# A change to a kernel

A Trainium2 kernel in Tile. Each change is traced through the code before it is run; then its result is given, and at the end why.

## The inputs

The reference program's inputs, by name, type and shape:

~~~text
x: float32 [4, 512, 256]
ctx_2048: float32 [4, 1024, 512]
mask_S_fk1: float32 [512]
mask_S_fk0: float32 [512]
L0_xattn_Wq: float32 [256, 1024]
L0_xattn_Wk: float32 [512, 1024]
L0_xattn_Wv: float32 [512, 1024]
L0_xattn_Wo: float32 [1024, 256]
L0_xattn_bo: float32 [256]
L0_xattn_token_indices_A: int32 [2]
L0_xattn_token_indices_B: int32 [2]
L1_xattn_wq: float32 [256, 256]
L1_xattn_wk: float32 [512, 64]
L1_xattn_wv: float32 [512, 64]
L1_xattn_wo: float32 [256, 256]
L1_xattn_norm_w: float32 [256]
L2_xattn_Wq: float32 [256, 1024]
L2_xattn_Wk: float32 [512, 1024]
L2_xattn_Wv: float32 [512, 1024]
L2_xattn_Wo: float32 [1024, 256]
L2_xattn_bo: float32 [256]
L2_xattn_token_indices_A: int32 [2]
L2_xattn_token_indices_B: int32 [2]
L3_xattn_Wq: float32 [256, 1024]
L3_xattn_Wk: float32 [512, 1024]
L3_xattn_Wv: float32 [512, 1024]
L3_xattn_Wo: float32 [1024, 256]
L3_xattn_bo: float32 [256]
L3_xattn_token_indices_A: int32 [2]
L3_xattn_token_indices_B: int32 [2]
~~~

## The kernel

This version passes the check below.

~~~python
from contextlib import ExitStack
import concourse.bass as bass
import concourse.tile as tile
from concourse import mybir
from concourse.masks import make_identity
from concourse._compat import with_exitstack
FP = mybir.dt.float32
I32 = mybir.dt.int32
AF = mybir.ActivationFunctionType
ALU = mybir.AluOpType
AX = mybir.AxisListType
PSUM = bass.MemoryType.PSUM
P = 128
B, S, C = 4, 512, 256
T, CT = 1024, 512
NI = S // P
NT = T // P
KC = C // P
KT = CT // P
EPS = 1e-5
SUPPRESS = 20.0
BIG = 3.0e38
class Group:
    def __init__(self, **kw):
        self.__dict__.update(kw)
@with_exitstack
def kernel_body(ctx: ExitStack, tc: tile.TileContext, a: dict, out: bass.AP):
    nc = tc.nc
    def pool(name, bufs, **kw):
        return ctx.enter_context(tc.tile_pool(name=name, bufs=bufs, **kw))
    const = pool("const", 1)
    state = pool("state", 2)
    weights = pool("weights", 2)
    proj = pool("proj", 2)
    probs = pool("probs", 6)
    probs_t = pool("probs_t", 4)
    stage = pool("stage", 2)
    small = pool("small", 8)
    ps_s = pool("ps_s", 2, space=PSUM)
    ps_m = pool("ps_m", 3, space=PSUM)
    ps_o = pool("ps_o", 1, space=PSUM)
    ident = const.tile([P, P], FP, tag="ident", name="ident")
    make_identity(nc, ident)
    ones = const.tile([P, P], FP, tag="ones", name="ones")
    nc.vector.memset(ones, 1.0)
    eps = const.tile([P, 1], FP, tag="eps", name="eps")
    nc.vector.memset(eps, EPS)
    def psum_m(name):
        return ps_m.tile([P, 512], FP, tag="m", name=name)
    ctx_t = [const.tile([P, KT, T], FP, tag=f"ctx{b}", name=f"ctx{b}") for b in range(B)]
    xs = {}
    def new_state(l, b):
        xs[l, b] = state.tile([P, KC, S], FP, tag=f"x{b}", name=f"x_{l}_{b}")
        return xs[l, b]
    def load_x(b):
        raw = probs.tile([P, NI, C], FP, tag="p", name=f"xraw{b}")
        nc.sync.dma_start(out=raw, in_=a["x"][b].rearrange("(i p) c -> p i c", p=P))
        x = new_state(0, b)
        for kc in range(KC):
            m = psum_m(f"xt_{b}_{kc}")
            for i in range(NI):
                nc.tensor.transpose(m[:, i * P : (i + 1) * P], raw[:, i, kc * P : (kc + 1) * P], ident)
            nc.vector.tensor_copy(x[:, kc, :], m)
    def load_ctx(b):
        for t in range(NT):
            raw = stage.tile([P, CT], FP, tag="raw", name=f"craw_{b}_{t}")
            nc.sync.dma_start(out=raw, in_=a["ctx_2048"][b, t * P : (t + 1) * P, :])
            m = psum_m(f"ct_{b}_{t}")
            for k in range(KT):
                nc.tensor.transpose(m[:, k * P : (k + 1) * P], raw[:, k * P : (k + 1) * P], ident)
            copy = nc.scalar.copy if t % 2 else nc.vector.tensor_copy
            copy(ctx_t[b][:, :, t * P : (t + 1) * P], m.rearrange("p (k q) -> p k q", q=P))
    def load_pair_weights(l, p):
        cols = slice(p * P, (p + 1) * P)
        w = {}
        for n, kk in (("q", KC), ("k", KT), ("v", KT)):
            w[n] = weights.tile([P, kk, P], FP, tag=f"w{n}", name=f"w{n}_{l}_{p}")
            nc.sync.dma_start(
                out=w[n], in_=a[f"L{l}_xattn_W{n}"][:, cols].rearrange("(k p) c -> p k c", p=P)
            )
        w["o"] = weights.tile([P, C], FP, tag="wo", name=f"wo_{l}_{p}")
        nc.sync.dma_start(out=w["o"], in_=a[f"L{l}_xattn_Wo"][cols, :])
        return w
    gq = {}
    def load_gq_weights():
        wq = const.tile([P, 4, KC, 4, 32], FP, tag="gwq", name="gwq")
        wo = const.tile([P, 4, C], FP, tag="gwo", name="gwo")
        nc.gpsimd.memset(wq, 0.0)
        nc.gpsimd.memset(wo, 0.0)
        raw = stage.tile([P, KC, 4, 4, 16], FP, tag="raw", name="gwq_raw")
        nc.sync.dma_start(
            out=raw.rearrange("p k g r d -> p k (g r d)"),
            in_=a["L1_xattn_wq"].rearrange("(k p) c -> p k c", p=P),
        )
        for r in range(4):
            for k in range(KC):
                nc.gpsimd.tensor_copy(wq[:, r, k, :, 0:16], raw[:, k, :, r, :])
        gq["q"] = wq
        for g in range(4):
            nc.sync.dma_start(
                out=wo[32 * g : 32 * g + 16, :, :],
                in_=a["L1_xattn_wo"][64 * g : 64 * (g + 1), :].rearrange("(r d) c -> d r c", d=16),
            )
        gq["o"] = wo
        for n in "kv":
            w = weights.tile([P, KT, 4, 32], FP, tag=f"w{n}", name=f"gw{n}")
            nc.gpsimd.memset(w, 0.0)
            raw = stage.tile([P, KT, 4, 16], FP, tag="raw", name=f"gw{n}_raw")
            nc.sync.dma_start(
                out=raw.rearrange("p k g d -> p k (g d)"),
                in_=a[f"L1_xattn_w{n}"].rearrange("(k p) c -> p k c", p=P),
            )
            for k in range(KT):
                nc.gpsimd.tensor_copy(w[:, k, :, 0:16], raw[:, k, :, :])
            gq[n] = w.rearrange("p k g d -> p k (g d)")
    masks = const.tile([P, 2, NI], FP, tag="masks", name="masks")
    def load_masks():
        for j, n in enumerate(("mask_S_fk1", "mask_S_fk0")):
            nc.sync.dma_start(out=masks[:, j, :], in_=a[n].rearrange("(i p) -> p i", p=P))
        nc.vector.tensor_scalar(masks, masks, 1.0, SUPPRESS, ALU.subtract, ALU.mult)
    def make_bias(l):
        idx_i = small.tile([P, 4], I32, tag="idx_i", name=f"idx_i{l}", bufs=1)
        for j, n in enumerate("AB"):
            nc.sync.dma_start(
                out=idx_i[:, 2 * j : 2 * j + 2],
                in_=a[f"L{l}_xattn_token_indices_{n}"].partition_broadcast(P),
            )
        idx = small.tile([P, 4], FP, tag="idx", name=f"idx{l}", bufs=1)
        wrap = small.tile([P, 4], FP, tag="wrap", name=f"wrap{l}", bufs=1)
        nc.vector.tensor_copy(idx, idx_i)
        nc.vector.tensor_scalar(wrap, idx, 0.0, float(T), ALU.is_lt, ALU.mult)
        nc.vector.tensor_tensor(idx, idx, wrap, ALU.add)
        key = probs.tile([P, T], FP, tag="p", name=f"key{l}")
        nc.gpsimd.iota(
            key, pattern=[[1, T]], base=0, channel_multiplier=0, allow_small_or_imprecise_dtypes=True
        )
        at = []
        for j in range(2):
            t = probs.tile([P, T], FP, tag="p", name=f"at{l}_{j}")
            nc.vector.tensor_scalar(t, key, idx[:, 2 * j : 2 * j + 1], None, ALU.is_equal)
            nc.vector.scalar_tensor_tensor(
                t, key, idx[:, 2 * j + 1 : 2 * j + 2], t, ALU.is_equal, ALU.max
            )
            at.append(t)
        nc.vector.scalar_tensor_tensor(at[0], at[1], 0.5, at[0], ALU.is_lt, ALU.mult)
        bias = const.tile([P, NI, T], FP, tag="bias", name=f"bias{l}")
        for i in range(NI):
            nc.vector.tensor_scalar(bias[:, i, :], at[0], masks[:, 0, i : i + 1], None, ALU.mult)
            nc.vector.scalar_tensor_tensor(
                bias[:, i, :], at[1], masks[:, 1, i : i + 1], bias[:, i, :], ALU.mult, ALU.add
            )
        return bias
    def load_column(name, tag):
        t = small.tile([P, KC], FP, tag=tag, name=tag + name, bufs=2)
        nc.sync.dma_start(out=t, in_=a[name].rearrange("(k p) -> p k", p=P))
        return t
    def project_k(g, w, b):
        kt = proj.tile([P, T], FP, tag="kt", name=f"kt_{g}")
        for n in range(2):
            m = psum_m(f"k_{g}_{n}")
            for k in range(KT):
                nc.tensor.matmul(
                    m, lhsT=w[:, k, :], rhs=ctx_t[b][:, k, n * 512 : (n + 1) * 512],
                    start=(k == 0), stop=(k == KT - 1),
                )
            nc.scalar.copy(kt[:, n * 512 : (n + 1) * 512], m)
        return kt
    def project_v(g, w, b):
        v = proj.tile([P, NT, P], FP, tag="v", name=f"v_{g}")
        for n in range(2):
            m = psum_m(f"v_{g}_{n}")
            for t in range(4):
                for k in range(KT):
                    nc.tensor.matmul(
                        m[:, t * P : (t + 1) * P],
                        lhsT=ctx_t[b][:, k, (4 * n + t) * P : (4 * n + t + 1) * P], rhs=w[:, k, :],
                        start=(k == 0), stop=(k == KT - 1),
                    )
            nc.scalar.copy(v[:, 4 * n : 4 * n + 4, :], m.rearrange("p (t q) -> p t q", q=P))
        return v
    def project_q(g, w, x, scale):
        qt = proj.tile([P, S], FP, tag="qt", name=f"qt_{g}")
        m = psum_m(f"q_{g}")
        for k in range(KC):
            nc.tensor.matmul(m, lhsT=w[:, k, :], rhs=x[:, k, :], start=(k == 0), stop=(k == KC - 1))
        nc.vector.tensor_scalar_mul(qt, m, scale)
        return qt
    def rms_norm(b, x, w):
        sq = probs.tile([P, KC, S], FP, tag="p", name=f"sq{b}")
        nc.gpsimd.tensor_tensor(sq, x, x, ALU.mult)
        m = psum_m(f"ms{b}")
        for k in range(KC):
            nc.tensor.matmul(m, lhsT=ones, rhs=sq[:, k, :], start=(k == 0), stop=(k == KC - 1))
        inv = probs.tile([P, KC, S], FP, tag="p", name=f"inv{b}")
        nc.scalar.activation(inv[:, 0, :], m, AF.Sqrt, bias=eps, scale=1.0 / C)
        nc.vector.reciprocal(inv[:, 1, :], inv[:, 0, :])
        xn = proj.tile([P, KC, S], FP, tag="xn", name=f"xn{b}", bufs=1)
        for k in range(KC):
            nc.vector.tensor_tensor(xn[:, k, :], x[:, k, :], inv[:, 1, :], ALU.mult)
            nc.vector.tensor_scalar(xn[:, k, :], xn[:, k, :], w[:, k : k + 1], None, ALU.mult)
        return xn
    def scores(u):
        g, i = u.group, u.i
        ps = [ps_s.tile([P, T], FP, tag="s", name=f"s_{u.name}_{j}") for j in range(2)]
        for n in range(2):
            for j in range(2):
                rows = slice(u.rows[j], u.rows[j] + g.width)
                nc.tensor.matmul(
                    ps[j][:, n * 512 : (n + 1) * 512],
                    lhsT=g.qt[rows, i * P : (i + 1) * P], rhs=g.kt[rows, n * 512 : (n + 1) * 512],
                    start=True, stop=True,
                )
        u.p = [probs.tile([P, T], FP, tag="p", name=f"p_{u.name}_{j}") for j in range(2)]
        nmax = small.tile([P, 2], FP, tag="nmax", name=f"nmax_{u.name}")
        u.sum = small.tile([P, 2], FP, tag="sum", name=f"sum_{u.name}")
        for j in range(2):
            if g.bias is not None:
                nc.vector.tensor_tensor_reduce(
                    out=u.p[j], in0=ps[j], in1=g.bias[:, i, :], scale=-1.0, scalar=BIG,
                    op0=ALU.add, op1=ALU.min, accum_out=nmax[:, j : j + 1],
                )
                src, sign = u.p[j], -1.0
            else:
                nc.vector.tensor_reduce(nmax[:, j : j + 1], ps[j], AX.X, ALU.max, negate=True)
                src, sign = ps[j], 1.0
            nc.scalar.activation(
                u.p[j], src, AF.Exp, bias=nmax[:, j : j + 1], scale=sign, accum_out=u.sum[:, j : j + 1]
            )
    def normalise(u):
        rec = small.tile([P, 2], FP, tag="rec", name=f"rec_{u.name}")
        nc.vector.reciprocal(rec, u.sum)
        for j in range(2):
            nc.gpsimd.tensor_scalar(u.p[j], u.p[j], rec[:, j : j + 1], 1.0, ALU.mult, ALU.mult)
    def transpose_probs(u):
        u.pt = []
        for j in range(2):
            pt = probs_t.tile([P, NT, P], FP, tag="pt", name=f"pt_{u.name}_{j}")
            for n in range(2):
                m = psum_m(f"pt_{u.name}_{j}_{n}")
                for t in range(4):
                    nc.tensor.transpose(
                        m[:, t * P : (t + 1) * P], u.p[j][:, (4 * n + t) * P : (4 * n + t + 1) * P], ident
                    )
                copy = nc.scalar.copy if n else nc.vector.tensor_copy
                copy(pt[:, 4 * n : 4 * n + 4, :], m.rearrange("p (t q) -> p t q", q=P))
            u.pt.append(pt)
    def attend(u):
        g, i = u.group, u.i
        if u.first:
            g.po = ps_o.tile([P, S], FP, tag="o", name=f"o_{g.name}")
        for t in range(NT):
            for j in range(2):
                rows = slice(u.rows[j], u.rows[j] + g.width)
                nc.tensor.matmul(
                    g.po[rows, i * P : (i + 1) * P], lhsT=g.v[:, t, rows], rhs=u.pt[j][:, t, :],
                    start=(t == 0), stop=(t == NT - 1),
                )
        if u.last:
            g.ot = proj.tile([P, S], FP, tag="ot", name=f"ot_{g.name}")
            nc.scalar.copy(g.ot, g.po)
    def project_out(u):
        if not u.last:
            return
        g = u.group
        x, acc = xs[g.l, g.b], xs.get((g.l + 1, g.b))
        if acc is None:
            acc = new_state(g.l + 1, g.b)
        for k in range(KC):
            m = psum_m(f"y_{g.name}_{k}")
            nc.tensor.matmul(m, lhsT=g.wo[:, k * P : (k + 1) * P], rhs=g.ot, start=True, stop=True)
            if not g.opens:
                nc.vector.tensor_tensor(acc[:, k, :], m, acc[:, k, :], ALU.add)
            elif g.bo is not None:
                nc.vector.scalar_tensor_tensor(
                    acc[:, k, :], m, g.bo[:, k : k + 1], x[:, k, :], ALU.add, ALU.add
                )
            else:
                nc.vector.tensor_tensor(acc[:, k, :], m, x[:, k, :], ALU.add)
        if g.ends:
            store(g.b, acc)
    def store(b, x):
        o = probs.tile([P, NI, C], FP, tag="p", name=f"out{b}")
        for h in range(NI // 2):
            m = psum_m(f"out_{b}_{h}")
            for i in range(2):
                for k in range(KC):
                    nc.tensor.transpose(
                        m[:, i * C + k * P : i * C + (k + 1) * P],
                        x[:, k, (2 * h + i) * P : (2 * h + i + 1) * P], ident,
                    )
            nc.scalar.copy(o[:, 2 * h : 2 * h + 2, :], m.rearrange("p (i c) -> p i c", c=C))
        nc.sync.dma_start(out=out[b].rearrange("(i p) c -> p i c", p=P), in_=o)
    layer = {}
    groups = []
    for l in (0, 1, 2, 3):
        if l == 1:
            for b in range(B):
                for r in range(4):
                    groups.append(Group(l=l, p=r, b=b, width=32, opens=r == 0, ends=False))
        else:
            for p in range(8):
                for b in range(B):
                    groups.append(Group(l=l, p=p, b=b, width=64, opens=p == 0, ends=l == 3 and p == 7))
    pair_w = {}
    def want_pair(l, p):
        if (l, p) not in pair_w:
            pair_w[l, p] = load_pair_weights(l, p)
        return pair_w[l, p]
    shared = {}
    def prepare(g):
        l, p, b = g.l, g.p, g.b
        g.name = f"{l}_{p}_{b}"
        if l != 1:
            w = want_pair(l, p)
            if l == 0 and p == 0:
                if b == 0:
                    load_masks()
                    layer["bo"] = load_column("L0_xattn_bo", "bo")
                    layer["bias"] = make_bias(0)
                load_x(b)
                load_ctx(b)
            elif p == 0 and b == 0:
                layer["bo"] = load_column(f"L{l}_xattn_bo", "bo")
                if l == 3:
                    layer["bias"] = make_bias(3)
            if b == 1:
                if p < 7:
                    want_pair(l, p + 1)
                elif l == 0:
                    load_gq_weights()
                    layer["norm_w"] = load_column("L1_xattn_norm_w", "nw")
                elif l == 2:
                    want_pair(3, 0)
            g.bias, g.bo, g.wo = layer["bias"], layer["bo"], w["o"]
            g.kt = project_k(g.name, w["k"], b)
            g.v = project_v(g.name, w["v"], b)
            g.qt = project_q(g.name, w["q"], xs[l, b], 0.125)
        else:
            if p == 0:
                shared["xn"] = rms_norm(b, xs[1, b], layer["norm_w"])
                shared["kt"] = project_k(g.name, gq["k"], b)
                shared["v"] = project_v(g.name, gq["v"], b)
            if b == 1 and p == 0:
                layer["bias"] = make_bias(2)
            if b == B - 1 and p == 2:
                want_pair(2, 0)
            g.bias = g.bo = None
            g.kt, g.v, g.wo = shared["kt"], shared["v"], gq["o"][:, p, :]
            wq = gq["q"][:, p].rearrange("p k g d -> p k (g d)")
            g.qt = project_q(g.name, wq, shared["xn"], 0.25)
    units = []
    for g in groups:
        of = [(i, h) for h in range(P // g.width // 2) for i in range(NI)]
        for n, (i, h) in enumerate(of):
            rows = [(2 * h + j) * g.width for j in range(2)]
            units.append(
                Group(group=g, i=i, rows=rows, first=n == 0, last=n == len(of) - 1,
                      name=f"{g.l}_{g.p}_{g.b}_{h}_{i}")
            )
    prepare(groups[0])
    stages = (scores, normalise, transpose_probs, attend, project_out)
    for n in range(len(units) + len(stages) - 1):
        for d, run in enumerate(stages):
            if 0 <= n - d < len(units):
                run(units[n - d])
        if n + 1 < len(units) and units[n + 1].first:
            prepare(units[n + 1].group)
def kernel(**inputs):
    import numpy as _np
    import concourse.bacc as _bacc
    import concourse.tile as _tile
    from concourse import mybir as _mybir
    from concourse.bass_utils import run_bass_kernel_spmd as _run
    nc = _bacc.Bacc("TRN2", target_bir_lowering=False, num_devices=1)
    arrays, args = {}, {}
    for name, value in inputs.items():
        v = _np.ascontiguousarray(value)
        arrays[f"in_{name}_dram"] = v
        args[name] = nc.dram_tensor(
            f"in_{name}_dram", v.shape, _mybir.dt.from_np(v.dtype), kind="ExternalInput"
        ).ap()
    out = nc.dram_tensor("out_0_dram", (B, S, C), _mybir.dt.float32, kind="ExternalOutput").ap()
    with _tile.TileContext(nc) as tc:
        kernel_body(tc, args, out)
    r = _run(nc, [arrays], core_ids=[0])
    return r.results[0]["out_0_dram"]
~~~

## The check

Each version is built for the chip and then run in the instruction-level simulator with its race detector on. The run must end, and the outputs must be finite and agree with the reference within bounds. A version can fail by a data race, a semaphore race, a deadlock, NaN or inf, wrong values, a read of memory that it has not written, or a refusal by the build. The simulator fills memory that was never written with NaN and refuses most reads of bytes that still belong to an earlier tile. Tile gives a tile its slot at its first write; tiles of one tag take their slots in the order in which the code first writes them, while other ready work may be reordered; a deadlock over slots is found when the kernel is built.

## Change 1, to the kernel above

~~~diff
--- before.py
+++ after.py
@@ -5,6 +5,7 @@
 from concourse.masks import make_identity
 from concourse._compat import with_exitstack
 FP = mybir.dt.float32
+BF = mybir.dt.bfloat16
 I32 = mybir.dt.int32
 AF = mybir.ActivationFunctionType
 ALU = mybir.AluOpType
@@ -19,269 +20,384 @@
 KT = CT // P
 EPS = 1e-5
 SUPPRESS = 20.0
-BIG = 3.0e38
 class Group:
     def __init__(self, **kw):
         self.__dict__.update(kw)
+        self.masked = self.l != 1
+        self.width = 64 if self.masked else 32
+        self.base = 0 if self.masked else 64 * self.h
+        self.rows = [slice(self.base + j * self.width, self.base + (j + 1) * self.width) for j in range(2)]
+        self.name = f"{self.l}_{self.b}_{self.u}"
+def units(b):
+    out = []
+    for l in range(4):
+        for u in range(8):
+            out.append(
+                Group(l=l, b=b, u=u, p=u, r=u // 2, h=u % 2, first=u == 0, last=u == 7)
+            )
+    return out
+def order():
+    streams = [units(0) + units(2), units(1) + units(3)]
+    at, out, ended, gq_ended = [0, 0], [], {}, -9
+    def ready(s):
+        if at[s] == len(streams[s]):
+            return False
+        g, n = streams[s][at[s]], len(out)
+        if g.first and g.l > 0 and n < ended[g.l - 1, g.b] + (4 if g.l == 1 else 3):
+            return False
+        return not (g.first and g.l == 1 and n < gq_ended + 2)
+    while any(at[s] < len(streams[s]) for s in range(2)):
+        want = sorted(range(2), key=lambda s: at[s] + (8.5 if s else 0))
+        s = next((s for s in want if ready(s)), None)
+        if s == 1 and at[1] == 0 and at[0] < 8:
+            s = None
+        if s is None:
+            out.append(None)
+            continue
+        g = streams[s][at[s]]
+        if g.last:
+            ended[g.l, g.b] = len(out)
+            if g.l == 1:
+                gq_ended = len(out)
+        out.append(g)
+        at[s] += 1
+    return out
 @with_exitstack
 def kernel_body(ctx: ExitStack, tc: tile.TileContext, a: dict, out: bass.AP):
     nc = tc.nc
-    def pool(name, bufs, **kw):
-        return ctx.enter_context(tc.tile_pool(name=name, bufs=bufs, **kw))
-    const = pool("const", 1)
-    state = pool("state", 2)
-    weights = pool("weights", 2)
-    proj = pool("proj", 2)
-    probs = pool("probs", 6)
-    probs_t = pool("probs_t", 4)
-    stage = pool("stage", 2)
-    small = pool("small", 8)
-    ps_s = pool("ps_s", 2, space=PSUM)
-    ps_m = pool("ps_m", 3, space=PSUM)
-    ps_o = pool("ps_o", 1, space=PSUM)
-    ident = const.tile([P, P], FP, tag="ident", name="ident")
+    def pool(name, **kw):
+        return ctx.enter_context(tc.tile_pool(name=name, bufs=1, **kw))
+    sb = pool("sb")
+    ps = pool("ps", space=PSUM)
+    def t_(shape, tag, name, bufs=1, dtype=FP):
+        return sb.tile(shape, dtype, tag=tag, name=name, bufs=bufs)
+    def ps_m(name):
+        return ps.tile([P, 512], FP, tag="m", name=name, bufs=2)
+    def ps_s(name):
+        return ps.tile([P, 1024], FP, tag="s", name=name, bufs=2)
+    def st_tile(name, shape=(P, 2, 512)):
+        return t_(list(shape), "st", name, bufs=16)
+    ctx.enter_context(tc.manual_schedule())
+    ident = t_([P, P], "ident", "ident")
     make_identity(nc, ident)
-    ones = const.tile([P, P], FP, tag="ones", name="ones")
+    ones = t_([P, P], "ones", "ones")
     nc.vector.memset(ones, 1.0)
-    eps = const.tile([P, 1], FP, tag="eps", name="eps")
+    eps = t_([P, 1], "eps", "eps")
     nc.vector.memset(eps, EPS)
-    def psum_m(name):
-        return ps_m.tile([P, 512], FP, tag="m", name=name)
-    ctx_t = [const.tile([P, KT, T], FP, tag=f"ctx{b}", name=f"ctx{b}") for b in range(B)]
-    xs = {}
-    def new_state(l, b):
-        xs[l, b] = state.tile([P, KC, S], FP, tag=f"x{b}", name=f"x_{l}_{b}")
-        return xs[l, b]
-    def load_x(b):
-        raw = probs.tile([P, NI, C], FP, tag="p", name=f"xraw{b}")
-        nc.sync.dma_start(out=raw, in_=a["x"][b].rearrange("(i p) c -> p i c", p=P))
-        x = new_state(0, b)
-        for kc in range(KC):
-            m = psum_m(f"xt_{b}_{kc}")
-            for i in range(NI):
-                nc.tensor.transpose(m[:, i * P : (i + 1) * P], raw[:, i, kc * P : (kc + 1) * P], ident)
-            nc.vector.tensor_copy(x[:, kc, :], m)
-    def load_ctx(b):
-        for t in range(NT):
-            raw = stage.tile([P, CT], FP, tag="raw", name=f"craw_{b}_{t}")
-            nc.sync.dma_start(out=raw, in_=a["ctx_2048"][b, t * P : (t + 1) * P, :])
-            m = psum_m(f"ct_{b}_{t}")
-            for k in range(KT):
-                nc.tensor.transpose(m[:, k * P : (k + 1) * P], raw[:, k * P : (k + 1) * P], ident)
-            copy = nc.scalar.copy if t % 2 else nc.vector.tensor_copy
-            copy(ctx_t[b][:, :, t * P : (t + 1) * P], m.rearrange("p (k q) -> p k q", q=P))
-    def load_pair_weights(l, p):
-        cols = slice(p * P, (p + 1) * P)
-        w = {}
-        for n, kk in (("q", KC), ("k", KT), ("v", KT)):
-            w[n] = weights.tile([P, kk, P], FP, tag=f"w{n}", name=f"w{n}_{l}_{p}")
-            nc.sync.dma_start(
-                out=w[n], in_=a[f"L{l}_xattn_W{n}"][:, cols].rearrange("(k p) c -> p k c", p=P)
-            )
-        w["o"] = weights.tile([P, C], FP, tag="wo", name=f"wo_{l}_{p}")
-        nc.sync.dma_start(out=w["o"], in_=a[f"L{l}_xattn_Wo"][cols, :])
-        return w
-    gq = {}
-    def load_gq_weights():
-        wq = const.tile([P, 4, KC, 4, 32], FP, tag="gwq", name="gwq")
-        wo = const.tile([P, 4, C], FP, tag="gwo", name="gwo")
-        nc.gpsimd.memset(wq, 0.0)
-        nc.gpsimd.memset(wo, 0.0)
-        raw = stage.tile([P, KC, 4, 4, 16], FP, tag="raw", name="gwq_raw")
-        nc.sync.dma_start(
-            out=raw.rearrange("p k g r d -> p k (g r d)"),
-            in_=a["L1_xattn_wq"].rearrange("(k p) c -> p k c", p=P),
-        )
-        for r in range(4):
-            for k in range(KC):
-                nc.gpsimd.tensor_copy(wq[:, r, k, :, 0:16], raw[:, k, :, r, :])
-        gq["q"] = wq
-        for g in range(4):
-            nc.sync.dma_start(
-                out=wo[32 * g : 32 * g + 16, :, :],
-                in_=a["L1_xattn_wo"][64 * g : 64 * (g + 1), :].rearrange("(r d) c -> d r c", d=16),
-            )
-        gq["o"] = wo
-        for n in "kv":
-            w = weights.tile([P, KT, 4, 32], FP, tag=f"w{n}", name=f"gw{n}")
-            nc.gpsimd.memset(w, 0.0)
-            raw = stage.tile([P, KT, 4, 16], FP, tag="raw", name=f"gw{n}_raw")
-            nc.sync.dma_start(
-                out=raw.rearrange("p k g d -> p k (g d)"),
-                in_=a[f"L1_xattn_w{n}"].rearrange("(k p) c -> p k c", p=P),
-            )
-            for k in range(KT):
-                nc.gpsimd.tensor_copy(w[:, k, :, 0:16], raw[:, k, :, :])
-            gq[n] = w.rearrange("p k g d -> p k (g d)")
-    masks = const.tile([P, 2, NI], FP, tag="masks", name="masks")
+    sel = t_([P, 4, 32], "sel", "sel")
+    nc.vector.tensor_copy(
+        sel, ident.rearrange("p (g d) -> p g d", d=32)[:, :, 16:17].to_broadcast([P, 4, 32])
+    )
+    def one_row(j):
+        t = ident[:, j : j + 1]
+        return t
+    part = t_([P, 5], "part", "part")
+    for n in range(3):
+        nc.vector.tensor_tensor(part[:, n : n + 1], one_row(n), one_row(3 + n), ALU.add)
+        nc.vector.tensor_tensor(part[:, n : n + 1], part[:, n : n + 1], one_row(64 + n), ALU.add)
+        nc.vector.tensor_tensor(part[:, n : n + 1], part[:, n : n + 1], one_row(67 + n), ALU.add)
+    for n in range(2):
+        nc.vector.reduce_sum(part[:, 3 + n : 4 + n], ident[:, 3 * n : 3 * n + 3], axis=AX.X)
+        rest = t_([P, 1], "rest", f"rest{n}")
+        nc.vector.reduce_sum(rest, ident[:, 64 + 3 * n : 64 + 3 * n + 3], axis=AX.X)
+        nc.vector.tensor_tensor(part[:, 3 + n : 4 + n], part[:, 3 + n : 4 + n], rest, ALU.add)
+    aug_q = t_([P, S], "aug_q", "aug_q", dtype=BF)
+    aug_k = {}
     def load_masks():
-        for j, n in enumerate(("mask_S_fk1", "mask_S_fk0")):
-            nc.sync.dma_start(out=masks[:, j, :], in_=a[n].rearrange("(i p) -> p i", p=P))
-        nc.vector.tensor_scalar(masks, masks, 1.0, SUPPRESS, ALU.subtract, ALU.mult)
-    def make_bias(l):
-        idx_i = small.tile([P, 4], I32, tag="idx_i", name=f"idx_i{l}", bufs=1)
+        m = st_tile("mask", (P, S))
+        nc.vector.memset(m, 0.0)
+        for j in range(2):
+            for n, name in enumerate(("mask_S_fk1", "mask_S_fk0")):
+                nc.sync.dma_start(
+                    out=m[64 * j + 3 * n : 64 * j + 3 * n + 3, :], in_=a[name].partition_broadcast(3)
+                )
+        nc.vector.tensor_scalar(m, m, 1.0, SUPPRESS, ALU.subtract, ALU.mult)
+        total = st_tile("mask_total", (P, S))
+        nc.vector.memset(total, 0.0)
+        for n in range(3):
+            piece = st_tile(f"mask_bf{n}", (P, S))
+            low = piece.bitcast(BF)[:, 0:S]
+            nc.vector.tensor_copy(low, m)
+            wide = st_tile(f"mask_wide{n}", (P, S))
+            nc.vector.tensor_copy(wide, low)
+            nc.vector.scalar_tensor_tensor(
+                total, wide, part[:, n : n + 1], total, ALU.mult, ALU.add
+            )
+            if n < 2:
+                nc.vector.tensor_tensor(m, m, wide, ALU.subtract)
+        nc.vector.tensor_copy(aug_q, total)
+    def make_keys(l):
+        idx_i = t_([P, 4], "idx_i", f"idx_i{l}", dtype=I32)
         for j, n in enumerate("AB"):
             nc.sync.dma_start(
                 out=idx_i[:, 2 * j : 2 * j + 2],
                 in_=a[f"L{l}_xattn_token_indices_{n}"].partition_broadcast(P),
             )
-        idx = small.tile([P, 4], FP, tag="idx", name=f"idx{l}", bufs=1)
-        wrap = small.tile([P, 4], FP, tag="wrap", name=f"wrap{l}", bufs=1)
+        idx = t_([P, 4], "idx", f"idx{l}")
+        wrap = t_([P, 4], "wrap", f"wrap{l}")
         nc.vector.tensor_copy(idx, idx_i)
         nc.vector.tensor_scalar(wrap, idx, 0.0, float(T), ALU.is_lt, ALU.mult)
         nc.vector.tensor_tensor(idx, idx, wrap, ALU.add)
-        key = probs.tile([P, T], FP, tag="p", name=f"key{l}")
+        key = st_tile(f"key{l}", (P, T))
         nc.gpsimd.iota(
             key, pattern=[[1, T]], base=0, channel_multiplier=0, allow_small_or_imprecise_dtypes=True
         )
         at = []
         for j in range(2):
-            t = probs.tile([P, T], FP, tag="p", name=f"at{l}_{j}")
+            t = st_tile(f"at{l}_{j}", (P, T))
             nc.vector.tensor_scalar(t, key, idx[:, 2 * j : 2 * j + 1], None, ALU.is_equal)
             nc.vector.scalar_tensor_tensor(
                 t, key, idx[:, 2 * j + 1 : 2 * j + 2], t, ALU.is_equal, ALU.max
             )
             at.append(t)
         nc.vector.scalar_tensor_tensor(at[0], at[1], 0.5, at[0], ALU.is_lt, ALU.mult)
-        bias = const.tile([P, NI, T], FP, tag="bias", name=f"bias{l}")
-        for i in range(NI):
-            nc.vector.tensor_scalar(bias[:, i, :], at[0], masks[:, 0, i : i + 1], None, ALU.mult)
-            nc.vector.scalar_tensor_tensor(
-                bias[:, i, :], at[1], masks[:, 1, i : i + 1], bias[:, i, :], ALU.mult, ALU.add
-            )
-        return bias
-    def load_column(name, tag):
-        t = small.tile([P, KC], FP, tag=tag, name=tag + name, bufs=2)
+        nc.vector.tensor_scalar(at[0], at[0], part[:, 3:4], None, ALU.mult)
+        aug_k[l] = t_([P, T], f"aug_k{l}", f"aug_k{l}", dtype=BF)
+        nc.vector.scalar_tensor_tensor(
+            aug_k[l], at[1], part[:, 4:5], at[0], ALU.mult, ALU.add
+        )
+    columns = {}
+    def load_column(name):
+        t = t_([P, KC], "col" + name, "col" + name)
         nc.sync.dma_start(out=t, in_=a[name].rearrange("(k p) -> p k", p=P))
-        return t
-    def project_k(g, w, b):
-        kt = proj.tile([P, T], FP, tag="kt", name=f"kt_{g}")
-        for n in range(2):
-            m = psum_m(f"k_{g}_{n}")
+        columns[name] = t
+    xs, ctx_t = {}, {}
+    def new_state(l, b):
+        xs[l, b] = t_([P, KC, S], "x", f"x_{l}_{b}", bufs=5)
+        return xs[l, b]
+    def load_parts(b, first):
+        def raw_tile(name, shape):
+            return st_tile(name, shape) if first else t_(list(shape), "stage", name)
+        def part_x():
+            raw = raw_tile(f"xraw{b}", (P, NI, C))
+            nc.sync.dma_start(out=raw, in_=a["x"][b].rearrange("(i p) c -> p i c", p=P))
+            def rest():
+                x = new_state(0, b)
+                for kc in range(KC):
+                    m = ps_m(f"xt_{b}_{kc}")
+                    for i in range(NI):
+                        nc.tensor.transpose(
+                            m[:, i * P : (i + 1) * P], raw[:, i, kc * P : (kc + 1) * P], ident
+                        )
+                    nc.scalar.copy(x[:, kc, :], m)
+            return rest
+        def part_ctx(n):
+            if n == 0:
+                ctx_t[b] = t_([P, KT, T], "ctx", f"ctx{b}", bufs=3)
+            raw = raw_tile(f"craw_{b}_{n}", (P, 2, CT))
+            nc.sync.dma_start(
+                out=raw,
+                in_=a["ctx_2048"][b, 2 * n * P : 2 * (n + 1) * P, :].rearrange("(t p) c -> p t c", p=P),
+            )
+            def rest():
+                for i in range(2):
+                    t = 2 * n + i
+                    m = ps_m(f"ct_{b}_{t}")
+                    for k in range(KT):
+                        nc.tensor.transpose(
+                            m[:, k * P : (k + 1) * P], raw[:, i, k * P : (k + 1) * P], ident
+                        )
+                    nc.scalar.copy(
+                        ctx_t[b][:, :, t * P : (t + 1) * P], m.rearrange("p (k q) -> p k q", q=P)
+                    )
+            return rest
+        return [lambda n=n: part_ctx(n) for n in range(4)] + [part_x]
+    def w_tile(g, n, kk, bufs):
+        return t_([P, kk, P], f"w{n}", f"w{n}_{g.name}", bufs=bufs)
+    def load_k(g):
+        if g.masked or g.first:
+            g.wk = load_kv(g, "k")
+    def load_kv(g, n):
+        w = w_tile(g, n, KT, 2)
+        if g.masked:
+            nc.sync.dma_start(
+                out=w,
+                in_=a[f"L{g.l}_xattn_W{n}"][:, g.p * P : (g.p + 1) * P].rearrange("(k p) c -> p k c", p=P),
+            )
+        else:
+            nc.gpsimd.memset(w, 0.0)
+            for k in range(KT):
+                nc.sync.dma_start(
+                    out=w[:, k, :].rearrange("p (g d) -> p g d", d=32)[:, :, 0:16],
+                    in_=a[f"L1_xattn_w{n}"][k * P : (k + 1) * P, :].rearrange("p (g d) -> p g d", d=16),
+                )
+        return w
+    def load_qvo(g):
+        if g.masked or g.first:
+            g.wv = load_kv(g, "v")
+        if g.masked:
+            cols = slice(g.p * P, (g.p + 1) * P)
+            g.wq = w_tile(g, "q", KC, 2)
+            nc.sync.dma_start(
+                out=g.wq, in_=a[f"L{g.l}_xattn_Wq"][:, cols].rearrange("(k p) c -> p k c", p=P)
+            )
+            g.wo = t_([P, C], "wo", f"wo_{g.name}", bufs=5)
+            nc.sync.dma_start(out=g.wo, in_=a[f"L{g.l}_xattn_Wo"][cols, :])
+        elif g.h == 0:
+            g.wq = w_tile(g, "q", KC, 2)
+            nc.gpsimd.memset(g.wq, 0.0)
+            for k in range(KC):
+                nc.sync.dma_start(
+                    out=g.wq[:, k, :].rearrange("p (g d) -> p g d", d=32)[:, :, 0:16],
+                    in_=a["L1_xattn_wq"][k * P : (k + 1) * P, :].rearrange(
+                        "p (g r d) -> p g r d", r=4, d=16
+                    )[:, :, g.r, :],
+                )
+        else:
+            g.wo = t_([P, C], "wo", f"wo_{g.name}", bufs=5)
+            nc.gpsimd.memset(g.wo, 0.0)
+            for i in range(4):
+                at = 64 * i + 16 * g.r
+                nc.sync.dma_start(out=g.wo[32 * i : 32 * i + 16, :], in_=a["L1_xattn_wo"][at : at + 16, :])
+    gq = {}
+    def k_half(g, n):
+        if n == 0:
+            g.kt = t_([P, T], "kt" if g.masked else "kt1", f"kt_{g.name}", bufs=2 if g.masked else 1)
+        m = ps_m(f"k_{g.name}_{n}")
+        for k in range(KT):
+            nc.tensor.matmul(
+                m, lhsT=g.wk[:, k, :], rhs=ctx_t[g.b][:, k, n * 512 : (n + 1) * 512],
+                start=(k == 0), stop=(k == KT - 1),
+            )
+        nc.scalar.copy(g.kt[:, n * 512 : (n + 1) * 512], m)
+    def v_half(g, n):
+        if n == 0:
+            g.v = t_([P, NT, P], "v" if g.masked else "v1", f"v_{g.name}", bufs=2 if g.masked else 1)
+        m = ps_m(f"v_{g.name}_{n}")
+        for t in range(4):
             for k in range(KT):
                 nc.tensor.matmul(
-                    m, lhsT=w[:, k, :], rhs=ctx_t[b][:, k, n * 512 : (n + 1) * 512],
+                    m[:, t * P : (t + 1) * P],
+                    lhsT=ctx_t[g.b][:, k, (4 * n + t) * P : (4 * n + t + 1) * P], rhs=g.wv[:, k, :],
                     start=(k == 0), stop=(k == KT - 1),
                 )
-            nc.scalar.copy(kt[:, n * 512 : (n + 1) * 512], m)
-        return kt
-    def project_v(g, w, b):
-        v = proj.tile([P, NT, P], FP, tag="v", name=f"v_{g}")
-        for n in range(2):
-            m = psum_m(f"v_{g}_{n}")
-            for t in range(4):
-                for k in range(KT):
+        nc.scalar.copy(g.v[:, 4 * n : 4 * n + 4, :], m.rearrange("p (t q) -> p t q", q=P))
+        if not g.masked:
+            v = g.v.rearrange("p t (g d) -> p t g d", d=32)
+            nc.vector.memset(v[:, 4 * n : 4 * n + 4, :, 16:17], 1.0)
+    def project_q(g):
+        g.qt = t_([P, S], "qt" if g.masked else "qt1", f"qt_{g.name}", bufs=2 if g.masked else 1)
+        x = xs[g.l, g.b] if g.masked else gq[g.b, "xn"]
+        m = ps_m(f"q_{g.name}")
+        for k in range(KC):
+            nc.tensor.matmul(m, lhsT=g.wq[:, k, :], rhs=x[:, k, :], start=(k == 0), stop=(k == KC - 1))
+        nc.scalar.mul(g.qt, m, 0.125 if g.masked else 0.25)
+    def rms_norm(b):
+        x, w = xs[1, b], columns["L1_xattn_norm_w"]
+        xn = t_([P, KC, S], "xn", f"xn{b}")
+        nc.gpsimd.tensor_tensor(xn, x, x, ALU.mult)
+        m = ps_m(f"ms{b}")
+        for k in range(KC):
+            nc.tensor.matmul(m, lhsT=ones, rhs=xn[:, k, :], start=(k == 0), stop=(k == KC - 1))
+        inv = t_([P, S], "stage", f"inv{b}")
+        nc.scalar.activation(inv, m, AF.Sqrt, bias=eps, scale=1.0 / C)
+        nc.vector.reciprocal(inv, inv)
+        for k in range(KC):
+            nc.vector.tensor_tensor(xn[:, k, :], x[:, k, :], inv, ALU.mult)
+            nc.vector.tensor_scalar(xn[:, k, :], xn[:, k, :], w[:, k : k + 1], None, ALU.mult)
+        gq[b, "xn"] = xn
+    def scores(g):
+        g.st = []
+        g.mx = t_([P, 2, S], "mx", f"mx_{g.name}")
+        for t in range(NT):
+            m = ps_s(f"s_{g.name}_{t}")
+            keys = slice(t * P, (t + 1) * P)
+            for j in range(2):
+                nc.tensor.matmul(
+                    m[:, j * S : (j + 1) * S], lhsT=g.kt[g.rows[j], keys], rhs=g.qt[g.rows[j], :],
+                    start=True, stop=not g.masked,
+                )
+            if g.masked:
+                for j in range(2):
                     nc.tensor.matmul(
-                        m[:, t * P : (t + 1) * P],
-                        lhsT=ctx_t[b][:, k, (4 * n + t) * P : (4 * n + t + 1) * P], rhs=w[:, k, :],
-                        start=(k == 0), stop=(k == KT - 1),
+                        m[:, j * S : (j + 1) * S], lhsT=aug_k[g.l][g.rows[j], keys],
+                        rhs=aug_q[g.rows[j], :], start=False, stop=True,
                     )
-            nc.scalar.copy(v[:, 4 * n : 4 * n + 4, :], m.rearrange("p (t q) -> p t q", q=P))
-        return v
-    def project_q(g, w, x, scale):
-        qt = proj.tile([P, S], FP, tag="qt", name=f"qt_{g}")
-        m = psum_m(f"q_{g}")
-        for k in range(KC):
-            nc.tensor.matmul(m, lhsT=w[:, k, :], rhs=x[:, k, :], start=(k == 0), stop=(k == KC - 1))
-        nc.vector.tensor_scalar_mul(qt, m, scale)
-        return qt
-    def rms_norm(b, x, w):
-        sq = probs.tile([P, KC, S], FP, tag="p", name=f"sq{b}")
-        nc.gpsimd.tensor_tensor(sq, x, x, ALU.mult)
-        m = psum_m(f"ms{b}")
-        for k in range(KC):
-            nc.tensor.matmul(m, lhsT=ones, rhs=sq[:, k, :], start=(k == 0), stop=(k == KC - 1))
-        inv = probs.tile([P, KC, S], FP, tag="p", name=f"inv{b}")
-        nc.scalar.activation(inv[:, 0, :], m, AF.Sqrt, bias=eps, scale=1.0 / C)
-        nc.vector.reciprocal(inv[:, 1, :], inv[:, 0, :])
-        xn = proj.tile([P, KC, S], FP, tag="xn", name=f"xn{b}", bufs=1)
-        for k in range(KC):
-            nc.vector.tensor_tensor(xn[:, k, :], x[:, k, :], inv[:, 1, :], ALU.mult)
-            nc.vector.tensor_scalar(xn[:, k, :], xn[:, k, :], w[:, k : k + 1], None, ALU.mult)
-        return xn
-    def scores(u):
-        g, i = u.group, u.i
-        ps = [ps_s.tile([P, T], FP, tag="s", name=f"s_{u.name}_{j}") for j in range(2)]
-        for n in range(2):
-            for j in range(2):
-                rows = slice(u.rows[j], u.rows[j] + g.width)
-                nc.tensor.matmul(
-                    ps[j][:, n * 512 : (n + 1) * 512],
-                    lhsT=g.qt[rows, i * P : (i + 1) * P], rhs=g.kt[rows, n * 512 : (n + 1) * 512],
-                    start=True, stop=True,
-                )
-        u.p = [probs.tile([P, T], FP, tag="p", name=f"p_{u.name}_{j}") for j in range(2)]
-        nmax = small.tile([P, 2], FP, tag="nmax", name=f"nmax_{u.name}")
-        u.sum = small.tile([P, 2], FP, tag="sum", name=f"sum_{u.name}")
-        for j in range(2):
-            if g.bias is not None:
-                nc.vector.tensor_tensor_reduce(
-                    out=u.p[j], in0=ps[j], in1=g.bias[:, i, :], scale=-1.0, scalar=BIG,
-                    op0=ALU.add, op1=ALU.min, accum_out=nmax[:, j : j + 1],
-                )
-                src, sign = u.p[j], -1.0
-            else:
-                nc.vector.tensor_reduce(nmax[:, j : j + 1], ps[j], AX.X, ALU.max, negate=True)
-                src, sign = ps[j], 1.0
-            nc.scalar.activation(
-                u.p[j], src, AF.Exp, bias=nmax[:, j : j + 1], scale=sign, accum_out=u.sum[:, j : j + 1]
-            )
-    def normalise(u):
-        rec = small.tile([P, 2], FP, tag="rec", name=f"rec_{u.name}")
-        nc.vector.reciprocal(rec, u.sum)
-        for j in range(2):
-            nc.gpsimd.tensor_scalar(u.p[j], u.p[j], rec[:, j : j + 1], 1.0, ALU.mult, ALU.mult)
-    def transpose_probs(u):
-        u.pt = []
-        for j in range(2):
-            pt = probs_t.tile([P, NT, P], FP, tag="pt", name=f"pt_{u.name}_{j}")
-            for n in range(2):
-                m = psum_m(f"pt_{u.name}_{j}_{n}")
-                for t in range(4):
-                    nc.tensor.transpose(
-                        m[:, t * P : (t + 1) * P], u.p[j][:, (4 * n + t) * P : (4 * n + t + 1) * P], ident
-                    )
-                copy = nc.scalar.copy if n else nc.vector.tensor_copy
-                copy(pt[:, 4 * n : 4 * n + 4, :], m.rearrange("p (t q) -> p t q", q=P))
-            u.pt.append(pt)
-    def attend(u):
-        g, i = u.group, u.i
-        if u.first:
-            g.po = ps_o.tile([P, S], FP, tag="o", name=f"o_{g.name}")
+            st = st_tile(f"st_{g.name}_{t}")
+            nc.scalar.copy(st, m.rearrange("p (j q) -> p j q", j=2))
+            g.st.append(st)
+            if t:
+                nc.vector.tensor_tensor(g.mx, g.st[0] if t == 1 else g.mx, st, ALU.max)
+    def attend(g):
+        po = ps.tile([P, S], FP, tag="o", name=f"o_{g.name}", bufs=1)
         for t in range(NT):
             for j in range(2):
-                rows = slice(u.rows[j], u.rows[j] + g.width)
                 nc.tensor.matmul(
-                    g.po[rows, i * P : (i + 1) * P], lhsT=g.v[:, t, rows], rhs=u.pt[j][:, t, :],
+                    po[g.rows[j], :], lhsT=g.v[:, t, g.rows[j]], rhs=g.st[t][:, j, :],
                     start=(t == 0), stop=(t == NT - 1),
                 )
-        if u.last:
-            g.ot = proj.tile([P, S], FP, tag="ot", name=f"ot_{g.name}")
-            nc.scalar.copy(g.ot, g.po)
-    def project_out(u):
-        if not u.last:
+        g.po = po
+        if g.masked:
+            g.psum = ps.tile([P, S], FP, tag="sum", name=f"sum_{g.name}", bufs=1)
+            for j in range(2):
+                nc.tensor.matmul(
+                    g.psum[g.rows[j], :], lhsT=ones[:, 0:64], rhs=g.acc[:, j, :], start=True, stop=True
+                )
+        else:
+            half = slice(g.base, g.base + 64)
+            if g.h == 0:
+                gq[g.b, "o"] = t_([P, S], "o1", f"o1_{g.name}")
+            nc.scalar.copy(gq[g.b, "o"][half, :], po[half, :])
+    def max_rows(g):
+        m = ps_s(f"mt_{g.name}")
+        for j in range(2):
+            for i in range(NI):
+                at = (j * NI + i) * P
+                nc.tensor.transpose(m[:, at : at + P], g.mx[:, j, i * P : (i + 1) * P], ident)
+        g.mcol = t_([P, 2 * NI], "mcol", f"mcol_{g.name}", bufs=2)
+        nc.vector.tensor_reduce(g.mcol, m.rearrange("p (n k) -> p n k", k=P), AX.X, ALU.max)
+    def max_everywhere(g):
+        g.mb = ps_s(f"mb_{g.name}")
+        for n in range(2 * NI):
+            nc.tensor.transpose(
+                g.mb[:, n * P : (n + 1) * P], g.mcol[:, n : n + 1].to_broadcast([P, P]), ident
+            )
+    def exponentials(g, t):
+        st = g.st[t]
+        nc.vector.tensor_tensor(st, st, g.mb.rearrange("p (j q) -> p j q", j=2), ALU.subtract)
+        nc.scalar.activation(st, st, AF.Exp)
+        if not g.masked or t == 0:
             return
-        g = u.group
+        if t == 1:
+            g.acc = t_([P, 2, S], "acc", f"acc_{g.name}")
+        nc.gpsimd.tensor_tensor(g.acc, g.st[0] if t == 1 else g.acc, st, ALU.add)
+    def normalise(g):
+        if g.masked:
+            g.ot = t_([P, S], "ot", f"ot_{g.name}")
+            nc.vector.reciprocal(g.ot, g.psum)
+            nc.vector.tensor_tensor(g.ot, g.po, g.ot, ALU.mult)
+        elif g.h == 1:
+            m = ps.tile([P, S], FP, tag="sum", name=f"sum_{g.name}", bufs=1)
+            nc.tensor.matmul(
+                m, lhsT=sel.rearrange("p g d -> p (g d)"), rhs=gq[g.b, "o"], start=True, stop=True
+            )
+            g.ot = t_([P, S], "ot", f"ot_{g.name}")
+            nc.vector.reciprocal(g.ot, m)
+            nc.vector.tensor_tensor(g.ot, gq[g.b, "o"], g.ot, ALU.mult)
+    def project_out(g):
+        if not g.masked and g.h == 0:
+            return
         x, acc = xs[g.l, g.b], xs.get((g.l + 1, g.b))
-        if acc is None:
+        opens = acc is None
+        if opens:
             acc = new_state(g.l + 1, g.b)
         for k in range(KC):
-            m = psum_m(f"y_{g.name}_{k}")
+            m = ps_m(f"y_{g.name}_{k}")
             nc.tensor.matmul(m, lhsT=g.wo[:, k * P : (k + 1) * P], rhs=g.ot, start=True, stop=True)
-            if not g.opens:
+            if not opens:
                 nc.vector.tensor_tensor(acc[:, k, :], m, acc[:, k, :], ALU.add)
-            elif g.bo is not None:
+            elif g.masked:
+                bo = columns[f"L{g.l}_xattn_bo"]
                 nc.vector.scalar_tensor_tensor(
-                    acc[:, k, :], m, g.bo[:, k : k + 1], x[:, k, :], ALU.add, ALU.add
+                    acc[:, k, :], m, bo[:, k : k + 1], x[:, k, :], ALU.add, ALU.add
                 )
             else:
                 nc.vector.tensor_tensor(acc[:, k, :], m, x[:, k, :], ALU.add)
-        if g.ends:
-            store(g.b, acc)
-    def store(b, x):
-        o = probs.tile([P, NI, C], FP, tag="p", name=f"out{b}")
+    def store(b):
+        x = xs[4, b]
+        o = t_([P, NI, C], "stage", f"out{b}")
         for h in range(NI // 2):
-            m = psum_m(f"out_{b}_{h}")
+            m = ps_m(f"out_{b}_{h}")
             for i in range(2):
                 for k in range(KC):
                     nc.tensor.transpose(
@@ -290,81 +406,71 @@
                     )
             nc.scalar.copy(o[:, 2 * h : 2 * h + 2, :], m.rearrange("p (i c) -> p i c", c=C))
         nc.sync.dma_start(out=out[b].rearrange("(i p) c -> p i c", p=P), in_=o)
-    layer = {}
-    groups = []
-    for l in (0, 1, 2, 3):
-        if l == 1:
-            for b in range(B):
-                for r in range(4):
-                    groups.append(Group(l=l, p=r, b=b, width=32, opens=r == 0, ends=False))
-        else:
-            for p in range(8):
-                for b in range(B):
-                    groups.append(Group(l=l, p=p, b=b, width=64, opens=p == 0, ends=l == 3 and p == 7))
-    pair_w = {}
-    def want_pair(l, p):
-        if (l, p) not in pair_w:
-            pair_w[l, p] = load_pair_weights(l, p)
-        return pair_w[l, p]
-    shared = {}
-    def prepare(g):
-        l, p, b = g.l, g.p, g.b
-        g.name = f"{l}_{p}_{b}"
-        if l != 1:
-            w = want_pair(l, p)
-            if l == 0 and p == 0:
-                if b == 0:
-                    load_masks()
-                    layer["bo"] = load_column("L0_xattn_bo", "bo")
-                    layer["bias"] = make_bias(0)
-                load_x(b)
-                load_ctx(b)
-            elif p == 0 and b == 0:
-                layer["bo"] = load_column(f"L{l}_xattn_bo", "bo")
-                if l == 3:
-                    layer["bias"] = make_bias(3)
-            if b == 1:
-                if p < 7:
-                    want_pair(l, p + 1)
-                elif l == 0:
-                    load_gq_weights()
-                    layer["norm_w"] = load_column("L1_xattn_norm_w", "nw")
-                elif l == 2:
-                    want_pair(3, 0)
-            g.bias, g.bo, g.wo = layer["bias"], layer["bo"], w["o"]
-            g.kt = project_k(g.name, w["k"], b)
-            g.v = project_v(g.name, w["v"], b)
-            g.qt = project_q(g.name, w["q"], xs[l, b], 0.125)
-        else:
-            if p == 0:
-                shared["xn"] = rms_norm(b, xs[1, b], layer["norm_w"])
-                shared["kt"] = project_k(g.name, gq["k"], b)
-                shared["v"] = project_v(g.name, gq["v"], b)
-            if b == 1 and p == 0:
-                layer["bias"] = make_bias(2)
-            if b == B - 1 and p == 2:
-                want_pair(2, 0)
-            g.bias = g.bo = None
-            g.kt, g.v, g.wo = shared["kt"], shared["v"], gq["o"][:, p, :]
-            wq = gq["q"][:, p].rearrange("p k g d -> p k (g d)")
-            g.qt = project_q(g.name, wq, shared["xn"], 0.25)
-    units = []
-    for g in groups:
-        of = [(i, h) for h in range(P // g.width // 2) for i in range(NI)]
-        for n, (i, h) in enumerate(of):
-            rows = [(2 * h + j) * g.width for j in range(2)]
-            units.append(
-                Group(group=g, i=i, rows=rows, first=n == 0, last=n == len(of) - 1,
-                      name=f"{g.l}_{g.p}_{g.b}_{h}_{i}")
-            )
-    prepare(groups[0])
-    stages = (scores, normalise, transpose_probs, attend, project_out)
-    for n in range(len(units) + len(stages) - 1):
-        for d, run in enumerate(stages):
-            if 0 <= n - d < len(units):
-                run(units[n - d])
-        if n + 1 < len(units) and units[n + 1].first:
-            prepare(units[n + 1].group)
+    groups = order()
+    place = {(g.l, g.b, g.u): n for n, g in enumerate(groups) if g is not None}
+    def at(n):
+        return groups[n] if 0 <= n < len(groups) else None
+    def share(g):
+        if not g.masked and not g.first:
+            head = groups[place[1, g.b, 0]]
+            g.kt, g.v = head.kt, head.v
+            if g.h == 1:
+                g.qt = groups[place[1, g.b, g.u - 1]].qt
+    parts = {}
+    for b in range(B):
+        first = place[0, b, 0]
+        for n, part_of in enumerate(load_parts(b, first == 0)):
+            parts.setdefault(-3 if first == 0 else first - 7 + n, []).append(part_of)
+    for n in range(-3, len(groups) + 3):
+        g, g1, g2 = at(n), at(n - 1), at(n - 2)
+        soon, next_ = at(n + 2), at(n + 1)
+        rests = [p() for p in parts.get(n, ())]
+        if n == -3:
+            load_k(at(0))
+            load_masks()
+            for l in (0, 2, 3):
+                load_column(f"L{l}_xattn_bo")
+                make_keys(l)
+            load_column("L1_xattn_norm_w")
+        if n > -3 and at(n + 3):
+            load_k(at(n + 3))
+        if soon:
+            load_qvo(soon)
+        if g:
+            share(g)
+            scores(g)
+        if g1:
+            attend(g1)
+        if g:
+            max_rows(g)
+        if g2:
+            project_out(g2)
+        if g:
+            max_everywhere(g)
+        work = []
+        for rest in rests:
+            work.append(rest)
+        if soon and (soon.masked or soon.first):
+            work += [lambda: k_half(soon, 0), lambda: k_half(soon, 1)]
+        if next_ and (next_.masked or next_.first):
+            work += [lambda: v_half(next_, 0), lambda: v_half(next_, 1)]
+        if next_ and (next_.masked or next_.h == 0):
+            work.append(lambda: project_q(next_))
+        left = list(range(NT)) if g else []
+        for i, w in enumerate(work):
+            w()
+            take = (NT * (i + 1)) // len(work) - (NT * i) // len(work)
+            for t in left[:take]:
+                exponentials(g, t)
+            left = left[take:]
+        for t in left:
+            exponentials(g, t)
+        if g1:
+            normalise(g1)
+        if soon and not soon.masked and soon.first:
+            rms_norm(soon.b)
+        if g2 and g2.l == 3 and g2.last:
+            store(g2.b)
 def kernel(**inputs):
     import numpy as _np
     import concourse.bacc as _bacc
~~~

### Trace

1. Hunks in order.
- Header: `BF` is added and `BIG` goes. `Group` derives `masked`, `width`, `base` and `rows`. `units` and `order` build the two-stream order.
- Pools: one SBUF pool and one PSUM pool, with `bufs` given per tile. PSUM tags are m (2), s (2), o (1) and sum (1). `tc.manual_schedule()` is entered.
- Constants: `sel`, `part`, `aug_q`, `aug_k`. `make_bias` becomes `make_keys`.
- Loads: x and ctx in parts through `st` or `stage`; wk, wv and wq have 2 slots, wo has 5.
- Compute: scores are transposed (keys on partitions), the maximum comes through `mx`, `mcol` and `mb`, and the probability transposes are gone.
- Main loop: steps -3 to len+2.

2. PSUM banks. m: 2x1; s: 1024 fp32 is two banks, x2 = 4; o: 1; sum: 1. The total is 8, which is exactly the capacity.

3. SBUF per partition.
- ident, ones, sel: 1536 B. aug_q: 1024. aug_k: three at 2048 = 6144.
- st: 16x4096 = 65536. x: 5x4096 = 20480. ctx: 3x16384 = 49152. stage: 4096.
- wk, wv: 4096 each. wq: 2048. wo: 5120.
- kt: 8192. kt1: 4096. v: 8192. v1: 4096. qt: 4096. qt1: 2048.
- xn, mx, acc: 12288. o1, ot: 4096.

These add to 210432. About a dozen tiny tiles at 32 B bring it near 210850. The Trainium skill's SBUF page gives roughly 208 KiB usable, 212992 B, so it fits by about 2 KiB.

4. Do the mask rows line up? DMAs put fk1 in rows 0-2 and 64-66, and fk0 in rows 3-5 and 67-69. `part` column n is 1 on rows n, 3+n, 64+n, 67+n. Column 3 marks 0-2 and 64-66, and column 4 marks 3-5 and 67-69. `total` takes piece n on exactly those rows, and the other rows become 0 through `part`. `m` is wholly written by `memset(m, 0.0)` before the DMAs. `piece` has only its first S bf16 elements written, and only `low` is read. The three pieces reconstruct the fp32 mask closely. The product with `aug_k` equals at0*mask0 + at1*mask1, as before.

5. Accumulation flags. For tile t, j=0 writes columns 0-511 (first bank) and j=1 writes 512-1023 (second). Each starts with `start=True, stop=not g.masked`, and then the aug matmul adds with start=False. Could the second start clear the first's bits? The zero region is one bank, and the two groups are in different banks. Row tiles 0-63 and 64-127 also stay in different banks, so the row-tile collision does not arise. In layer 1 the row tiles are 32 wide, again one per bank. In `attend`, all matmuls have K=128 and the j outputs occupy different quadrants, so their starts do not clear each other.

6. Maximum. `mx` is written first at t=1 from st[0] and st[1]. Transposing `mx[:, j, i*P:...]` puts queries on partitions. The reduction gives `mcol[q, j*4+i]`, and transposing its broadcast gives `mb[c, q] = max[q]`. All 1024 columns of both PSUM tiles are written before they are read. The DVE subtraction has one PSUM input and the result is in SBUF. `normalise` also has one PSUM tensor per instruction.

7. Order by hand. Stream 0 units 0-7 take n=0-7. At n=8-10 layer 1 of b0 must wait (7+4=11), so stream 1 runs units 0-2. Layer 1 of b0 opens at 11 and ends at 22. Layer 0 of b1 ends at 23; n=24 is None. Layer 2 of b0 starts at 25 and layer 1 of b1 at 27, ending at 40. n=41 is None, layer 3 of b0 starts at 42 and ends at 56, and b2 begins at 58. No two batches are in layer 1 together. The lag of about eight units repeats for b2 and b3.

8. State readiness. The last `project_out` of a layer is at ended+2. A masked next layer starts at ended+3 or later, and its `project_q` runs at first-1, in `work` after that `project_out`. For layer 1, `rms_norm` runs at the end of first-2 >= ended+2. Both are covered.

9. Slots by lifetime.
- wk: unit n+3 is loaded at step n, while `k_half(n+1)` was at n-1; two live.
- wv, wq: n+1 and n+2 live; two.
- wo: loaded at unit-2, read at unit+2, with the load first in its step; five live, five slots.
- kt: `scores(n)` precedes `k_half(n+2)`; two. v: `attend(n-1)` precedes `v_half(n+1)`; two.
- kt1: written at first-2 >= gq_ended, after that step's scores. v1: first-1 >= gq_ended+1, after `attend`.
- qt1: `scores` of the odd unit comes before the next even unit's `project_q`.
- acc, mx, o, sum, ot and o1: each last reader precedes the next first write in code order.

10. x has 5 slots. At n=55 the live states are x3 and x4 of b0, x2 and x3 of b1, and the new x0 of b2: five. At n=60 x1 of b2 opens, while x4 of b0 was stored at 58. ctx at n=51 holds b0, b1 and b2: three. When b3 arrives, b0 is finished.

11. st has 16 slots. In the steady state the 8 of g1 and the 8 of g are live; `attend(g1)` follows `scores(g)`, and g2's are already released. The prologue has 5 raws, 8 mask tiles and 9 key tiles, 22 in all. Is there a cycle, since the raws are read only later in code order? The 17th tile needs a slot, but the mask tiles' last accesses are already past. Slots come from a free pool, so one of these serves. A strict rotation would give it the first raw's slot; the description of the allocator does not say that. How `manual_schedule` acts is not printed.

12. s slots: `mb` lives through `exponentials`, while `mt` has been released. The next scores tiles take the free slot, then `mb`'s. No reader of `mb` comes after them.

13. Layer 1 values. V's column 16 of each group is set to 1 after the copy, so row 32g+16 of o is the sum. `sel[k, g, d] = ident[k, 32g+16]` spreads it over the group, and it is positive, so the reciprocal is finite. Row 16 of `wo` was zeroed by memset. Both halves of o1 are copied before `h == 1` reads them. The wq and wo slices match the former head mapping.

14. Operand checks. GpSimd touches only SBUF. The bf16 matmul has both operands bf16, and PSUM stays fp32. The broadcast transpose input is a zero-step free dimension with partitions in dim 0; the Trainium skill does not say this is barred. The lambdas over `soon` and `next_` are called in their own trip.

15. Weighing: no fault was followed to a failure. The riskiest access is the prologue's 17th `st` tile, closed by the released mask tiles after `nc.vector.tensor_copy(aug_q, total)`; the tight slot counts under the manual order come next. If it fails, a slot deadlock is likeliest. A pass is expected.

Verdict before the run: it passes the check (chance of passing: 77 in 100).

### Result

The version passed the check. It also gave the right result on a Trainium2 chip.

## Why change 1 passed

A near version deadlocked:

~~~text
DeadlockException: Deadlock detected!
Tile inv0_2395 (needed by I-2396, InstActivation from kernel.py::293) is waiting for a slot of tag 'ot' of pool 'sb' (bufs=1); all of that tag's slots are held by ot_0_1_0_2387.
Tile s_0_1_2_2_2424 (needed by I-2425, InstMatmult from kernel.py::306) is waiting for a slot of tag 's' of pool 'ps' (bufs=2); all of that tag's slots are held by s_0_1_2_0_2409, s_0_1_2_1_2416.
If the tiles on a line above must be live at the same time, raise bufs= for their tag or give some of them another tag.
  line 489, in kernel: with _tile.TileContext(nc) as tc:
~~~

From that version to this one:

~~~diff
--- before.py
+++ after.py
@@ -290,5 +290,5 @@
         for k in range(KC):
             nc.tensor.matmul(m, lhsT=ones, rhs=xn[:, k, :], start=(k == 0), stop=(k == KC - 1))
-        inv = t_([P, S], "ot", f"inv{b}")
+        inv = t_([P, S], "stage", f"inv{b}")
         nc.scalar.activation(inv, m, AF.Sqrt, bias=eps, scale=1.0 / C)
         nc.vector.reciprocal(inv, inv)
~~~

The easiest place to break is the scratch tile of `rms_norm`. The call runs at the end of a trip, after `normalise(g1)`, under `tc.manual_schedule()`. Batch 0's layer 1 opens at trip 11, so `rms_norm(0)` runs in trip 9. There `normalise` has just filled the one `ot` slot with `ot_0_1_0`, whose reader, `project_out`, comes in trip 10.

The near version put `inv0` under `ot`. Its message shows the `Sqrt` activation waiting for that slot. It also shows a matmul of trip 10's `scores` waiting for an `s` slot, held by `s_0_1_2_0` and `s_0_1_2_1`. Their `nc.scalar.copy` is likely queued behind the stuck activation, and `project_out` behind the stuck matmul, which closes the cycle.

`inv = t_([P, S], "stage", f"inv{b}")` avoids it. A `stage` raw tile is read by `rest()` in its own trip, before `rms_norm`. The last reader of `inv` is inside `rms_norm`, and `store` writes its `stage` tile afterwards and drains it by DMA. So no holder of the slot needs work placed after the waiting tile. In the earlier kernel `inv` sat in `probs` with 6 slots.

The rule, from the message and the code: with one slot, the old tile's last reader must not stand behind the new tile's first write. The chip run also gave the right result.

The trace in hindsight. The forecast rested on step 9, the lifetime walk, with the order of step 7, which recounts correctly: layer 1 of b0 at 11 to 22, b2 from 58. Step 3's sum is again 210432 B. Step 9 found `ot` sound but did not follow the `stage` slot, where `inv`, the raw tiles and the output tile meet; the near version failed because its `inv` was under `ot` instead. Step 11 counted 22 `st` tiles and left the allocator's choice open, and step 14 left the broadcast transpose input open. The pass settles that the build accepts both, and the chip run that its result is right. Steps 11 and 15 leaned on unprinted `manual_schedule` behaviour.

To carry over. When a manually ordered kernel puts a scratch tile under a tag with one slot, check at the call's exact place in the trip that the slot's current holder has already had its last reader, rather than having it in the next trip behind the same engines.
